# A change to a kernel

A Trainium2 kernel in raw Bass. Each change is traced through the code before it is run; then its result is given, and at the end why.

## The inputs

From the reference program:

~~~python
kernel_name = 'mk_gnn_preln_d4_gnn_r32_a3ace4'
~~~

The reference program's inputs, by name, type and shape:

~~~text
x: float32 [3125, 256]
src: int32 [53125]
dst: int32 [53125]
edge_attr_64: float32 [53125, 64]
edge_type_64: int32 [53125]
L0_gnn_eW1: float32 [576, 512]
L0_gnn_eb1: float32 [512]
L0_gnn_eW2: float32 [512, 256]
L0_gnn_eb2: float32 [256]
L0_gnn_nW1: float32 [512, 512]
L0_gnn_nb1: float32 [512]
L0_gnn_nW2: float32 [512, 256]
L0_gnn_nb2: float32 [256]
L0_gnn_ln_gamma: float32 [256]
L0_gnn_ln_beta: float32 [256]
L1_gnn_query_emb: float32 [256]
L1_gnn_Wq: float32 [256, 256]
L1_gnn_bq: float32 [256]
L1_gnn_Wk: float32 [256, 256]
L1_gnn_bk: float32 [256]
L1_gnn_Wv: float32 [256, 256]
L1_gnn_bv: float32 [256]
L1_gnn_rel_w: float32 [64, 64]
L1_gnn_Wo: float32 [256, 256]
L1_gnn_bo: float32 [256]
L1_gnn_gamma: float32 [256]
L1_gnn_beta: float32 [256]
L2_gnn_Wq: float32 [256, 256]
L2_gnn_bq: float32 [256]
L2_gnn_Wk: float32 [256, 256]
L2_gnn_bk: float32 [256]
L2_gnn_Wv: float32 [256, 256]
L2_gnn_bv: float32 [256]
L2_gnn_We: float32 [64, 256]
L2_gnn_be: float32 [256]
L2_gnn_bias: float32 [256]
L3_gnn_W: float32 [256, 256]
L3_gnn_att_src: float32 [256]
L3_gnn_att_dst: float32 [256]
L3_gnn_bias: float32 [256]
L3_gnn_W_ih: float32 [1024, 256]
L3_gnn_W_hh: float32 [1024, 256]
~~~

## The kernel

This version passes the check below. Parts that the changes do not touch are left out, as marked.

~~~python
import concourse.bass as bass
from concourse import mybir
from contextlib import ExitStack
import numpy as np
F32 = mybir.dt.float32
BF16 = mybir.dt.bfloat16
I32 = mybir.dt.int32
ALU = mybir.AluOpType
ACT = mybir.ActivationFunctionType
AX = mybir.AxisListType
P = 128
N_NODES = 3125
N_EDGES = 53125
D = 256
D2 = 2 * D
ED = 64
NB = -(-N_NODES // P)
NL = NB * P
QE = 4
NQ = -(-N_EDGES // QE)
EDGE_P = 125
EDGE_C = N_EDGES // EDGE_P
SPAN = 85
COLS = 17
HERE = 5
KEY_MAIN = 2.0
QUADS_MAX = NQ + NL + NB
UNROLL = 4
# ... lines 29 to 36 left out
REC = 16
R_SRC, R_REL, R_MASK, R_QUAD, R_BLOCK = 0, 4, 8, 12, 13
LANE = 9
SROW = ED + 4
XROW = D + 4
# ... lines 42 to 44 left out
    def sb(self, name, shape, dt=F32):
        return self.ctx.enter_context(self.nc.sbuf_tensor(f"{self.name}_{name}", shape, dt))
    def ps(self, name, shape, dt=F32):
        return self.ctx.enter_context(self.nc.psum_tensor(f"{self.name}_{name}", shape, dt))
    def sem(self, name):
        s = self.nc.alloc_semaphore(f"{self.name}_{name}")
        self.sems.append(s)
        return s
# ... lines 53 to 55 left out
class Chain:
    def __init__(self, eng, sem, base=0):
        self.eng, self.sem, self.base, self.n = eng, sem, base, 0
    def __call__(self, ins):
        self.n += 1
        ins.then_inc(self.sem, 1)
        self.eng.wait_ge(self.sem, self.base + self.n)
def bc(ap, axis, shape):
    return ap.unsqueeze(axis).broadcast_to(shape)
def blk(ap, b):
    v = ap[:, bass.ds(b, 1)]
    return v.rearrange("p a f -> p (a f)") if len(v.shape) == 3 else v
def first_steps(nc, S, A):
    with ExitStack() as ctx:
        ph = Phase(nc, ctx, "first")
        rows = ph.sb("rows", [SPAN, 2, EDGE_C // SPAN, EDGE_P], I32)
        rows_f = ph.sb("rows_f", [SPAN, 2, EDGE_C // SPAN, EDGE_P])
        ps = [ph.ps(f"ps{i}", [P, 512]) for i in range(2)]
        s_ld, s_iota, s_v, s_f, s_t = (ph.sem(n) for n in ("list_loaded", "iota_done", "dve_step", "rows_ready", "turned"))
# ... lines 75 to 96 left out
                step(dve.tensor_scalar(S["ident"][:, :], S["iota_c"][:, :], S["iota_p"][:, 0:1], None, ALU.is_equal))
# ... lines 98 to 106 left out
def rank_edges(nc, S, A):
    TURNS = EDGE_C // COLS
    with ExitStack() as ctx:
        ph = Phase(nc, ctx, "rank")
# ... lines 111 to 117 left out
        same = ph.sb("same", [EDGE_P, COLS, EDGE_P], BF16)
# ... lines 119 to 124 left out
        tot = ph.sb("tot", [P, NB])
        cum = ph.sb("cum", [P, NB])
        look = ph.sb("look", [EDGE_P, COLS, NB])
        W = EDGE_C * EDGE_P // 2
        flat = S["state"]
        oh_loT = flat[:, 0:W + 1].bitcast(BF16)[:, 0:2 * W + 1]
        HW = (EDGE_C * NB + 1) // 2
        before = [flat[:, W + 1 + h * HW:W + 1 + (h + 1) * HW].bitcast(BF16)[:, 0:EDGE_C * NB].rearrange("p (t n) -> p t n", n=NB)
                  for h in range(2)]
# ... lines 134 to 137 left out
        s_v, s_row, s_rused, s_oh, s_H, s_hist, s_deg, s_pre, s_L, s_lk, s_bf, s_a = (ph.sem(n) for n in (
            "dve_step", "row_loaded", "row_used", "onehot_ready", "hist_summed", "hist_copied", "deg_ready",
            "prefix_done", "lookup_done", "lookup_used", "before_ready", "constants_ready"))
        s_row = [s_row, ph.sem("row_loaded_b")]
        IN_A, IN_B = 7, 4
        with nc.Block() as block:
# ... lines 144 to 155 left out
            def _(pe):
                def histograms(t, h):
                    pe.wait_ge(s_oh, t + 1)
                    for j in range(COLS):
                        last = pe.matmul(psH[h][:, j * NB:(j + 1) * NB], oh_lo[:, j, :],
# ... lines 161 to 171 left out
                def lookup(g, h):
                    for j in range(COLS):
                        for i in range(2):
                            last = pe.matmul(psL[h][0:EDGE_P, j * NB:(j + 1) * NB],
# ... lines 176 to 193 left out
            def _(dve):
                step = Chain(dve, s_v)
                step(dve.tensor_copy(iota_b[:, :], S["iota_c"][:, :]))
                step(dve.tensor_scalar(tri_b[:, :], S["iota_c"][:, :], S["iota_p"][:, 0:1], None, ALU.is_lt))
# ... lines 198 to 207 left out
                def turn(t, h, half_turns):
# ... lines 209 to 270 left out
def sort_edges(nc, S, A):
    RING = 5
    TURNS = EDGE_C // (HERE * RING)
    with ExitStack() as ctx:
        ph = Phase(nc, ctx, "sort")
        row = ph.sb("row", [EDGE_P, RING, HERE, SROW])
        feat = ph.sb("feat", [EDGE_P, RING, HERE, ED])
# ... lines 278 to 281 left out
        s_row, s_pad, s_pd, s_v = (ph.sem(n) for n in ("rows_ready", "pad_ready", "pad_stored", "dve_step"))
        of = A["edge_attr_64"].rearrange("(t p) f -> p t f", p=EDGE_P)
        with nc.Block() as block:
# ... lines 285 to 294 left out
            def _(dve):
# ... lines 296 to 299 left out
                with dve.Fori(0, TURNS) as t:
                    step = Chain(dve, s_v, t * (3 * RING) + 1)
                    for k in range(RING):
                        at = bass.ds((t * RING + k) * HERE, HERE)
# ... lines 304 to 321 left out
def order_nodes(nc, S, A):
    with ExitStack() as ctx:
        ph = Phase(nc, ctx, "order")
# ... lines 325 to 334 left out
        W = PC * P
# ... lines 336 to 341 left out
        tot = ph.sb("tot", [P, NB])
# ... lines 343 to 365 left out
        s_iota, s_v, s_part, s_used = (ph.sem(n) for n in ("iota_done", "dve_step", "part_ready", "part_used"))
# ... lines 367 to 372 left out
        with nc.Block() as block:
# ... lines 374 to 431 left out
                dve.tensor_tensor(diag, bc(S["ident"][:, :], 1, [P, NB, P]),
                                  bc(key[:, :], 2, [P, NB, P]), ALU.mult).then_inc(s_diag, 1)
# ... lines 434 to 474 left out
            def _(pe):
# ... lines 476 to 491 left out
                for b in range(NB):
                    last = pe.matmul(pk[:, b * P:(b + 1) * P], S["ones"][:, :], diag[:, b, :], start=True, stop=True)
# ... lines 494 to 503 left out
def build_records(nc, S, A, i):
    with ExitStack() as ctx:
        ph = Phase(nc, ctx, f"rec{i}")
        GOT = (2 * QE, QE * SROW)[i]
        of = (A["edge_q"], S["sorted_d"].rearrange("(q e) f -> q (e f)", e=QE).bitcast(I32))[i]
# ... lines 509 to 520 left out
        rec = ph.sb("rec_w", [P, UNROLL, REC], I32)
        rec_f = rec[:, :, :].bitcast(F32)
        s_iota, s_bid, s_v, s_idx, s_got, s_rec, s_st = (ph.sem(n) for n in (
            "iota_done", "bids_loaded", "dve_step", "index_ready", "edges_gathered", "record_ready", "record_stored"))
        PRE = 1
        CH = 4 * 1 + 20
        with nc.Block() as block:
# ... lines 528 to 539 left out
            def _(pool):
                kw = dict(allow_small_or_imprecise_dtypes=True)
                pool.iota(place[:, :], [[1, UNROLL]], base=0, channel_multiplier=0, **kw).then_inc(s_iota, 1)
                pool.iota(slot[:, :, :], [[0, UNROLL], [1, QE]], base=0, channel_multiplier=0, **kw).then_inc(s_iota, 1)
                n = pool.value_load(S[f"turns{i}"][0:1, 0:1], min_val=1, max_val=NG_PAD // UNROLL)
                with pool.Fori(0, n) as t:
                    pool.wait_ge(s_idx, t + 1)
                    pool.nop(nofuse=True)
                    for k in range(UNROLL):
                        pool.indirect_dma_start(
                            out=got[:, k, :], out_offset=None, in_=of,
                            in_offset=bass.IndirectOffsetOnAxis(ap=quad_i[:, k:k + 1], axis=0)).then_inc(s_got, 16)
            @block.vector
            def _(dve):
                pre = Chain(dve, s_v)
                dve.wait_ge(s_iota, 2)
# ... lines 556 to 593 left out
    S = {}
    def sb(name, shape, dt=F32):
        S[name] = ctx.enter_context(nc.sbuf_tensor(name, shape, dt))
    def dram(name, shape, dt=F32):
        S[name] = nc.dram_tensor(name, shape, dt).ap()
# ... lines 599 to 604 left out
    sb("iota_c", [P, P])
    sb("iota_p", [P, 1])
    sb("ident", [P, P])
# ... lines 608 to 632 left out
def hold(eng, sem, value):
    eng.wait_ge(sem, value)
    eng.nop(nofuse=True)
# ... lines 636 to 658 left out
def fetch_nodes(nc, S, A):
    with ExitStack() as ctx:
        ph = Phase(nc, ctx, "fetch")
        row = ph.sb("row", [P, NB], I32)
        row_f = ph.sb("row_f", [P, NB])
        s_row, s_x, s_v = (ph.sem(n) for n in ("rows_ready", "x_loaded", "dve_step"))
        with nc.Block() as block:
# ... lines 666 to 672 left out
            def _(pool):
                pool.wait_ge(s_row, 1)
                for b in range(NB):
                    pool.indirect_dma_start(out=S["X"][:, b, :], out_offset=None, in_=A["x"][:, :],
                                            in_offset=bass.IndirectOffsetOnAxis(ap=row[:, b:b + 1], axis=0)).then_inc(s_x, 16)
                pool.wait_ge(s_x, 16 * NB)
        ph.close()
def make_tables(nc, S, A, layer):
    heads = (1, 4, 8, 1)[layer]
# ... lines 682 to 688 left out
    with ExitStack() as ctx:
        ph = Phase(nc, ctx, f"make{layer}")
# ... lines 691 to 698 left out
        row = ph.sb("row", [P, ROW])
        prod = ph.sb("prod", [P, D])
# ... lines 701 to 707 left out
        psT = ph.ps("psT", [P, 512])
# ... lines 709 to 711 left out
        s_w, s_v, s_var, s_root, s_wr, s_h, s_hst, s_T, s_hT, s_A, s_B, s_row, s_own, s_scat, s_dummy, s_wT, s_lr = (
            ph.sem(n) for n in ("weights_loaded", "dve_step", "var_ready", "root_ready", "weights_ready",
# ... lines 714 to 718 left out
        with nc.Block() as block:
            @block.sync
            def _(sp):
                def load(to, of):
                    sp.dma_start(to, of, allow_slow_non_contiguous=True).then_inc(s_w, 16)
# ... lines 724 to 748 left out
            def _(pool):
                pool.memset(last_row[:, :], LOW if layer == 0 else 0.0).then_inc(s_lr, 1)
                with pool.Fori(0, NB) as b:
                    hold(pool, s_row, b + 2)
                    pool.indirect_dma_start(out=tab[:, :], out_offset=bass.IndirectOffsetOnAxis(ap=idx[:, 0:1], axis=0),
                                            in_=row[:, :], in_offset=None).then_inc(s_scat, 16)
                pool.wait_ge(s_scat, 16 * NB)
            @block.scalar
            def _(act):
                take_root(act, stat, s_var, s_root, 1)
                act.wait_ge(s_h, 1)
                if layer == 1:
                    act.wait_ge(s_wr, 1)
                with act.Fori(0, NB) as b:
                    act.activation(hst[:, :], blk(S["H"], b), ACT.Copy).then_inc(s_hst, 1)
                    act.wait_ge(s_T, b + 1)
                    act.wait_ge(s_own, b + 1)
                    if layer == 1:
                        act.activation(hT[:, 0, :], psT[:, 0:P], ACT.Identity, bias=qe[:, 0:1])
                        act.activation(hT[:, 1, :], psT[:, P:D], ACT.Identity, bias=qe[:, 1:2]).then_inc(s_hT, 1)
                    else:
                        act.activation(hT[:, :, :], psT[:, 0:D].rearrange("p (c n) -> p c n", c=2), ACT.Copy).then_inc(s_hT, 1)
            @block.tensor
            def _(pe):
                pe.wait_ge(s_wr, 1)
                if gat:
                    for c in range(2):
                        for k in range(2):
                            last = pe.transpose(psW[:, (2 * k + c) * P:(2 * k + c + 1) * P], w_nat[:, c, k * P:(k + 1) * P], S["ident"][:, :])
                    last.then_inc(s_wT, 1)
                    pe.wait_ge(s_h, 1)
                with pe.Fori(0, NB) as b:
                    pe.wait_ge(s_hst, b + 1)
                    pe.transpose(psT[:, 0:P], hst[:, 0:P], S["ident"][:, :])
                    pe.transpose(psT[:, P:D], hst[:, P:D], S["ident"][:, :]).then_inc(s_T, 1)
# ... lines 784 to 792 left out
            def _(dve):
                step = Chain(dve, s_v)
                dve.wait_ge(s_w, 16 * n_loads + 16 * (layer == 2))
# ... lines 796 to 802 left out
                dve.nop().then_inc(s_wr, 1)
# ... lines 804 to 823 left out
                before = step.n
                with dve.Fori(0, NB) as b:
# ... lines 826 to 831 left out
                    elif not gat:
                        if layer == 1:
                            step(dve.tensor_tensor(row[:, :], psA[:, :], b_row[:, :], ALU.add))
                            dve.tensor_scalar(blk(S["big"], b)[:, D:D2], row[:, D:D2], empty[:, bass.ds(b, 1)], None, ALU.mult).then_inc(s_row, 1)
# ... lines 836 to 847 left out
                        dve.tensor_copy(blk(S["big"], b)[:, D:D2], row[:, 0:D])
# ... lines 849 to 857 left out
def edge_mlp(nc, S, A):
    with ExitStack() as ctx:
        ph = Phase(nc, ctx, "edge0")
        rec = ph.sb("rec", [P, UNROLL, REC], I32)
        feat = ph.sb("feat", [P, UNROLL, QE * ED])
        featT = ph.sb("featT", [P, 2, 2, P])
        ring = ph.sb("ring", [P, UNROLL, QE, D2])
        w_edge = ph.sb("w_edge", [P, D2])
        psT = [ph.ps(f"psT{i}", [P, 512]) for i in range(2)]
        psX = ph.ps("psX", [P, QE, D2])
        s_rec, s_done, s_feat = ([ph.sem(f"{n}{k}") for k in range(UNROLL)] for n in ("rec_loaded", "quad_done", "feat_loaded"))
        s_g = [[ph.sem(f"rows{k}_{h}") for h in range(2)] for k in range(UNROLL)]
        s_w, s_v, s_T, s_fT, s_x, s_xr = (ph.sem(n) for n in (
            "weights_loaded", "dve_step", "feat_turned", "featT_ready", "sums_ready", "sums_read"))
        turns = lambda eng: eng.value_load(S["turns0"][0:1, 0:1], min_val=1, max_val=NG_PAD // UNROLL)
        CH = UNROLL * QE
        with nc.Block() as block:
            @block.sync
            def _(sp):
                for h in range(2):
                    sp.dma_start(w_edge[h * ED:(h + 1) * ED, :], A["L0_gnn_eW1"][2 * D:2 * D + ED, :]).then_inc(s_w, 16)
                n = turns(sp)
                with sp.Fori(0, n) as t:
                    for k in range(UNROLL):
                        sp.wait_ge(s_done[k], t + 1)
                        sp.dma_start(rec[:, k, :], S["rec_d0"][bass.ds(t * UNROLL + k, 1), :, :].rearrange("a p f -> p (a f)")).then_inc(s_rec[k], 16)
            @block.gpsimd
            def _(pool):
                n = turns(pool)
                with pool.Fori(0, n) as t:
                    for k in range(UNROLL):
                        hold(pool, s_rec[k], (t + 1) * 16)
                        pool.indirect_dma_start(out=feat[:, k, :], out_offset=None, in_=A["feat_q"][:, :],
                                                in_offset=bass.IndirectOffsetOnAxis(ap=rec[:, k, R_QUAD:R_QUAD + 1], axis=0)).then_inc(s_feat[k], 16)
                        for s in range(QE):
                            pool.indirect_dma_start(out=ring[:, k, s, :], out_offset=None, in_=S["tab0"][:, :],
                                                    in_offset=bass.IndirectOffsetOnAxis(ap=rec[:, k, R_SRC + s:R_SRC + s + 1], axis=0)).then_inc(s_g[k][s // 2], 16)
            @block.scalar
            def _(act):
                act.nop().then_inc(s_fT, 1)
                n = turns(act)
                with act.Fori(0, n) as t:
                    for k in range(UNROLL):
                        act.wait_ge(s_T, t * UNROLL + (k + 1))
                        act.activation(featT[:, k % 2, :, :], psT[k % 2][:, 0:2 * P].rearrange("p (c n) -> p c n", c=2), ACT.Copy).then_inc(s_fT, 1)
            @block.tensor
            def _(pe):
                pe.wait_ge(s_w, 32)
                n = turns(pe)
                with pe.Fori(0, n) as t:
                    for k in range(UNROLL):
                        hold(pe, s_rec[k], (t + 1) * 16)
                        b = pe.value_load(rec[0:1, k, R_BLOCK:R_BLOCK + 1], min_val=0, max_val=NB - 1)
                        pe.wait_ge(s_feat[k], (t + 1) * 16)
                        pe.wait_ge(s_fT, t * UNROLL + (k + 1))
                        pe.transpose(psT[k % 2][:, 0:P], feat[:, k, 0:P], S["ident"][:, :])
                        pe.transpose(psT[k % 2][:, P:2 * P], feat[:, k, P:2 * P], S["ident"][:, :]).then_inc(s_T, 1)
                        pe.wait_ge(s_fT, t * UNROLL + (k + 2))
                        for s in range(QE):
                            if s % 2 == 0:
                                pe.wait_ge(s_xr, t * (2 * UNROLL) + (2 * k + s // 2 + 1))
                            lo = ED * (s % 2)
                            pe.matmul(psX[:, s, :], featT[lo:lo + ED, k % 2, s // 2, :], w_edge[lo:lo + ED, :], start=True, stop=False)
                            last = pe.matmul(psX[:, s, :], S["ident"][:, :], blk(S["big2"], b), start=False, stop=True)
                            if s % 2:
                                last.then_inc(s_x, 1)
            @block.vector
            def _(dve):
                dve.nop().then_inc(s_xr, 2)
                for k in range(UNROLL):
                    dve.nop().then_inc(s_done[k], 1)
                n = turns(dve)
                with dve.Fori(0, n) as t:
                    step = Chain(dve, s_v, t * CH)
                    for k in range(UNROLL):
                        hold(dve, s_rec[k], (t + 1) * 16)
                        b = dve.value_load(rec[0:1, k, R_BLOCK:R_BLOCK + 1], min_val=0, max_val=NB - 1)
                        for h in range(2):
                            dve.wait_ge(s_g[k][h], (t + 1) * 32)
                            dve.wait_ge(s_x, t * (2 * UNROLL) + (2 * k + h + 1))
                            both = ring[:, k, 2 * h:2 * h + 2, :]
                            dve.tensor_tensor(both, psX[:, 2 * h:2 * h + 2, :], both, ALU.add).then_inc(s_xr, 1)
                            dve.wait_ge(s_xr, t * (2 * UNROLL) + (2 * k + h + 3))
                            for s in (2 * h, 2 * h + 1):
                                step(dve.scalar_tensor_tensor(blk(S["big"], b), ring[:, k, s, :], 0.0, blk(S["big"], b), ALU.max, ALU.add))
                        dve.nop().then_inc(s_done[k], 1)
        ph.close()
def laid_out(inputs):
    a = {n: np.ascontiguousarray(v) for n, v in inputs.items()}
    pad = NQ * QE - N_EDGES
    src, rel, feat = a["src"], a.pop("edge_type_64"), a["edge_attr_64"]
    quads = lambda v: np.concatenate([v, np.zeros((pad,) + v.shape[1:], v.dtype)]).reshape(NQ, -1)
    a["edge_q"] = np.concatenate([quads(src), quads(rel)], axis=1)
    a["feat_q"] = quads(feat)
    return a
def update_nodes(nc, S, A):
    L = "L0_gnn_"
    with ExitStack() as ctx:
        ph = Phase(nc, ctx, "update")
        stat = ph.sb("stat", [P, 4, NB])
        wide = S["big2"][:, :, D:D2]
        Y = S["big2"][:, :, 0:D]
        sums = ph.sb("sums", [P, D2])
# ... lines 961 to 965 left out
        nW1 = ph.sb("nW1", [P, 4, D2])
# ... lines 967 to 972 left out
        psR, psH, psM, psU, psY = (ph.ps(n, [P, 512]) for n in ("psR", "psH", "psM", "psU", "psY"))
        s_w, s_v, s_var, s_root, s_deg, s_st, s_T, s_sT, s_M, s_mT, s_U, s_uT, s_Y, s_y = (
            ph.sem(n) for n in ("weights_loaded", "dve_step", "var_ready", "root_ready", "deg_ready",
                                "staged", "turned", "turned_copied", "agg_sums", "agg_copied", "up_sums",
                                "up_ready", "down_sums", "y_ready"))
        with nc.Block() as block:
            @block.sync
            def _(sp):
                chunks = lambda ap: ap.rearrange("(c p) n -> p c n", p=P)
                for to, of in ((eW2[:, :, :], chunks(A[L + "eW2"])), (nW1[:, :, :], chunks(A[L + "nW1"])),
# ... lines 983 to 987 left out
                    sp.dma_start(to, of, allow_slow_non_contiguous=True).then_inc(s_w, 16)
            @block.scalar
            def _(act):
                act.wait_ge(s_w, 16 * 9)
                with act.Fori(0, NB) as b:
                    act.activation(sums[:, :], blk(S["big"], b), ACT.Copy)
                    act.activation(hst[:, :], blk(S["H"], b), ACT.Copy).then_inc(s_st, 1)
                    act.wait_ge(s_T, b + 1)
                    act.activation(sumsT[:, :, :], psR[:, :].rearrange("p (c n) -> p c n", c=4), ACT.Copy)
                    act.activation(inT[:, 0:2, :], psH[:, 0:D].rearrange("p (c n) -> p c n", c=2), ACT.Copy).then_inc(s_sT, 1)
                    act.wait_ge(s_M, b + 1)
                    act.activation(inT[:, 2:4, :], psM[:, 0:D].rearrange("p (c n) -> p c n", c=2), ACT.Copy).then_inc(s_mT, 1)
                    act.wait_ge(s_U, b + 1)
                    for c in range(4):
                        last = act.activation(upT[:, c, :], psU[:, c * P:(c + 1) * P], ACT.Relu, bias=nb1[:, c:c + 1])
                    last.then_inc(s_uT, 1)
                take_root(act, stat, s_var, s_root, 1)
            @block.tensor
            def _(pe):
                pe.wait_ge(s_w, 16 * 9)
                pe.wait_ge(s_deg, 1)
                with pe.Fori(0, NB) as b:
                    pe.wait_ge(s_st, b + 1)
                    for c in range(4):
                        pe.transpose(psR[:, c * P:(c + 1) * P], sums[:, c * P:(c + 1) * P], S["ident"][:, :])
                    for c in range(2):
                        last = pe.transpose(psH[:, c * P:(c + 1) * P], hst[:, c * P:(c + 1) * P], S["ident"][:, :])
                    last.then_inc(s_T, 1)
                    pe.wait_ge(s_sT, b + 1)
                    for f in range(2):
                        to = psM[:, f * P:(f + 1) * P]
                        for c in range(4):
                            pe.matmul(to, eW2[:, c, f * P:(f + 1) * P], sumsT[:, c, :], start=(c == 0), stop=False)
                        last = pe.matmul(to, eb2[0:1, f * P:(f + 1) * P], blk(deg_row, b), start=False, stop=True)
                    last.then_inc(s_M, 1)
                    pe.wait_ge(s_mT, b + 1)
                    for f in range(4):
                        for c in range(4):
                            last = pe.matmul(psU[:, f * P:(f + 1) * P], nW1[:, c, f * P:(f + 1) * P], inT[:, c, :], start=(c == 0), stop=(c == 3))
                    last.then_inc(s_U, 1)
                    pe.wait_ge(s_uT, b + 1)
                    pe.wait_ge(s_y, b + 1)
                    for c in range(4):
                        last = pe.matmul(psY[:, 0:D], upT[:, c, :], nW2[:, c, :], start=(c == 0), stop=(c == 3))
                    last.then_inc(s_Y, 1)
            @block.vector
            def _(dve):
                step = Chain(dve, s_v)
                dve.wait_ge(s_w, 16 * 9)
                step(dve.tensor_copy(deg_row, deg_i[:, :].rearrange("a (b n) -> a b n", n=P)))
                dve.nop().then_inc(s_deg, 1)
                dve.nop().then_inc(s_y, 1)
                with dve.Fori(0, NB) as b:
                    dve.wait_ge(s_Y, b + 1)
                    dve.tensor_tensor(blk(Y, b), psY[:, 0:D], blk(S["H"], b), ALU.add).then_inc(s_y, 1)
                dve.wait_ge(s_y, NB + 1)
                row = lambda i: bc(rows[:, i, :], 1, [P, NB, D])
                step(dve.tensor_tensor(Y, Y, row(0), ALU.add))
                finish_layer(dve, step, S, Y, wide, stat, s_var, s_root, row(1), row(2))
        ph.close()
def finish_layer(dve, step, S, Y, wide, stat, s_var, s_root, gamma, beta):
    norm_begin(dve, step, Y, Y, stat, wide)
    dve.nop().then_inc(s_var, 1)
    dve.wait_ge(s_root, 1)
    norm_end(dve, step, Y, stat)
    step(dve.tensor_tensor(Y, Y, gamma, ALU.mult))
    step(dve.tensor_tensor(S["X"][:, :, :], S["X"][:, :, :], beta, ALU.add))
    step(dve.tensor_tensor(S["X"][:, :, :], S["X"][:, :, :], Y, ALU.add))
def attend(nc, S, A, layer):
    heads = (None, 4, 8)[layer]
    hd = D // heads
    ROWS = QE + 1
    with ExitStack() as ctx:
        ph = Phase(nc, ctx, f"edge{layer}")
        rec = ph.sb("rec", [P, UNROLL, REC], I32)
        FW = (None, ED, SROW)[layer]
        feat = ph.sb("feat", [P, UNROLL, QE, FW])
        PAIR = (None, 2, 1)[layer]
        TP = PAIR * ED
        featT = ph.sb("featT", [TP, 2, QE // PAIR, P])
# ... lines 1068 to 1088 stand in the diff
                for h in range(2):
                    if layer == 2:
                        sp.dma_start(w_edge[h * ED:(h + 1) * ED, :], A["L2_gnn_We"][:, :]).then_inc(s_w, 16)
                    else:
                        for i in range(heads):
                            sp.dma_start(w_edge[h * ED:(h + 1) * ED, i * hd:(i + 1) * hd], A["L1_gnn_rel_w"][:, :]).then_inc(s_w, 16)
                n = turns(sp)
                with sp.Fori(0, n) as t:
                    for k in range(UNROLL):
                        sp.wait_ge(s_done[k], t + 1)
# ... lines 1099 to 1175 stand in the diff
                n = turns(dve)
                with dve.Fori(0, n) as t:
                    step = Chain(dve, s_v, t * CH + PRE)
                    for k in range(UNROLL):
                        hold(dve, s_rec[k], (t + 1) * 16)
# ... lines 1181 to 1213 stand in the diff
    with ExitStack() as ctx:
        ph = Phase(nc, ctx, "project")
        stat = ph.sb("stat", [P, 4, NB])
        Y, wide = S["big2"][:, :, 0:D], S["big2"][:, :, D:D2]
        msg = ph.sb("msg", [P, D])
        msgT = ph.sb("msgT", [P, 2, P])
        Wo = ph.sb("Wo", [P, 2, D])
        rows = ph.sb("rows", [P, 3, D])
        rl = ph.sb("rl", [P, NB, heads])
        psT, psY = ph.ps("psT", [P, 512]), ph.ps("psY", [P, 512])
        s_w, s_v, s_var, s_root, s_n, s_st, s_T, s_mT, s_Y, s_y = (ph.sem(n) for n in (
            "weights_loaded", "dve_step", "var_ready", "root_ready", "normalised", "staged", "turned",
            "turned_copied", "out_sums", "y_ready"))
        with nc.Block() as block:
            @block.sync
            def _(sp):
                sp.dma_start(Wo[:, :, :], A[L + "Wo"].rearrange("(c p) n -> p c n", p=P)).then_inc(s_w, 16)
                for i, n in enumerate(("bo", "gamma", "beta")):
                    sp.dma_start(rows[:, i, :], rows_of(A[L + n], D)).then_inc(s_w, 16)
            @block.scalar
            def _(act):
                act.wait_ge(s_n, 1)
                with act.Fori(0, NB) as b:
                    act.activation(msg[:, :], blk(S["big"], b)[:, D:D2], ACT.Copy).then_inc(s_st, 1)
                    act.wait_ge(s_T, b + 1)
                    act.activation(msgT[:, :, :], psT[:, 0:D].rearrange("p (c n) -> p c n", c=2), ACT.Copy).then_inc(s_mT, 1)
                take_root(act, stat, s_var, s_root, 1)
            @block.tensor
            def _(pe):
                pe.wait_ge(s_w, 64)
                with pe.Fori(0, NB) as b:
                    pe.wait_ge(s_st, b + 1)
                    for c in range(2):
                        last = pe.transpose(psT[:, c * P:(c + 1) * P], msg[:, c * P:(c + 1) * P], S["ident"][:, :])
                    last.then_inc(s_T, 1)
                    pe.wait_ge(s_mT, b + 1)
                    pe.wait_ge(s_y, b + 1)
                    for c in range(2):
                        last = pe.matmul(psY[:, 0:D], msgT[:, c, :], Wo[:, c, :], start=(c == 0), stop=(c == 1))
                    last.then_inc(s_Y, 1)
            @block.vector
            def _(dve):
                step = Chain(dve, s_v)
                step(dve.reciprocal(rl[:, :, :], S["l"][:, :, 0:heads]))
                acc = all_heads(S["big"][:, :, D:D2], heads)
                step(dve.tensor_tensor(acc, acc, bc(rl[:, :, :], 3, [P, NB, heads, D // heads]), ALU.mult))
                dve.nop().then_inc(s_n, 1)
                dve.nop().then_inc(s_y, 1)
                with dve.Fori(0, NB) as b:
                    dve.wait_ge(s_Y, b + 1)
                    dve.tensor_tensor(blk(Y, b), psY[:, 0:D], blk(S["H"], b), ALU.add).then_inc(s_y, 1)
                dve.wait_ge(s_y, NB + 1)
                dve.wait_ge(s_w, 64)
                row = lambda i: bc(rows[:, i, :], 1, [P, NB, D])
                step(dve.tensor_tensor(Y, Y, row(0), ALU.add))
                finish_layer(dve, step, S, Y, wide, stat, s_var, s_root, row(1), row(2))
        ph.close()
def share_softmax(nc, S, A):
    heads = 8
    with ExitStack() as ctx:
        ph = Phase(nc, ctx, "share")
        mx = ph.sb("mx", [P, heads])
        mcol = ph.sb("mcol", [heads, 1])
        mcols = ph.sb("mcols", [heads, P])
        mall = ph.sb("mall", [P, heads])
        sc = ph.sb("sc", [P, NB, heads])
        ls = ph.sb("ls", [P, NB, heads])
        lsum = ph.sb("lsum", [P, heads])
        rz = ph.sb("rz", [P, heads])
        bias = ph.sb("bias", [P, D])
        ps1, ps2, ps3 = (ph.ps(f"ps{i}", [P, 512]) for i in range(3))
        s_w, s_v, s_mx, s_mt, s_col, s_all, s_d, s_e, s_l, s_z = (ph.sem(n) for n in (
            "bias_loaded", "dve_step", "max_ready", "max_turned", "col_ready", "max_spread", "diff_ready",
            "exp_ready", "sum_ready", "sum_spread"))
        with nc.Block() as block:
            @block.sync
            def _(sp):
                sp.dma_start(bias[:, :], rows_of(A["L2_gnn_bias"], D)).then_inc(s_w, 16)
            @block.scalar
            def _(act):
                act.wait_ge(s_d, 1)
                act.activation(sc[:, :, :], sc[:, :, :], ACT.Exp).then_inc(s_e, 1)
            @block.tensor
            def _(pe):
                pe.wait_ge(s_mx, 1)
                pe.transpose(ps1[0:heads, 0:P], mx[:, :], S["ident"][:, :]).then_inc(s_mt, 1)
                pe.wait_ge(s_col, 1)
                pe.matmul(ps2[:, 0:heads], mcols[:, :], S["ident"][0:heads, 0:heads], start=True, stop=True).then_inc(s_all, 1)
# ... lines 1302 to 1304 left out
            def _(dve):
                step = Chain(dve, s_v)
                step(dve.tensor_reduce(mx[:, :], S["m"][:, :, 0:heads].rearrange("p b h -> p h b"), AX.X, ALU.max))
                dve.nop().then_inc(s_mx, 1)
                dve.wait_ge(s_mt, 1)
                step(dve.tensor_reduce(mcol[:, :], ps1[0:heads, 0:P], AX.X, ALU.max))
                step(dve.tensor_scalar(mcols[:, :], S["ones"][0:heads, :], mcol[:, 0:1], None, ALU.mult))
# ... lines 1312 to 1314 left out
                step(dve.tensor_tensor(sc[:, :, :], S["m"][:, :, 0:heads], bc(mall[:, :], 1, [P, NB, heads]), ALU.subtract))
                dve.nop().then_inc(s_d, 1)
                dve.wait_ge(s_e, 1)
                step(dve.tensor_tensor(ls[:, :, :], S["l"][:, :, 0:heads], sc[:, :, :], ALU.mult))
                step(dve.tensor_reduce(lsum[:, :], ls[:, :, :].rearrange("p b h -> p h b"), AX.X, ALU.add))
# ... lines 1320 to 1322 left out
                step(dve.tensor_tensor(sc[:, :, :], sc[:, :, :], bc(rz[:, :], 1, [P, NB, heads]), ALU.mult))
                acc = all_heads(S["big"][:, :, D:D2], heads)
                step(dve.tensor_tensor(acc, acc, bc(sc[:, :, :], 3, [P, NB, heads, D // heads]), ALU.mult))
                X = S["X"][:, :, :]
                step(dve.tensor_tensor(X, X, S["big"][:, :, D:D2], ALU.add))
                dve.wait_ge(s_w, 16)
                step(dve.tensor_tensor(X, X, bc(bias[:, :], 1, [P, NB, D]), ALU.add))
        ph.close()
def gat_edges(nc, S, A):
    ROWS = QE + 1
    with ExitStack() as ctx:
        ph = Phase(nc, ctx, "edge3")
        rec = ph.sb("rec", [P, UNROLL, REC], I32)
        ring = ph.sb("ring", [P, UNROLL, QE, XROW])
        cat = ph.sb("cat", [P, ROWS])
        wgt = ph.sb("wgt", [P, ROWS])
        tot = ph.sb("tot", [P, 1])
        s_rec, s_done, s_g = ([ph.sem(f"{n}{k}") for k in range(UNROLL)] for n in ("rec_loaded", "quad_done", "rows_loaded"))
        s_v, s_cat, s_exp = (ph.sem(n) for n in ("dve_step", "scores_ready", "weights_ready"))
        turns = lambda eng: eng.value_load(S["turns0"][0:1, 0:1], min_val=1, max_val=NG_PAD // UNROLL)
        CH = 13 * UNROLL
        with nc.Block() as block:
            @block.sync
            def _(sp):
                n = turns(sp)
                with sp.Fori(0, n) as t:
                    for k in range(UNROLL):
                        sp.wait_ge(s_done[k], t + 1)
                        sp.dma_start(rec[:, k, :], S["rec_d0"][bass.ds(t * UNROLL + k, 1), :, :].rearrange("a p f -> p (a f)")).then_inc(s_rec[k], 16)
            @block.gpsimd
            def _(pool):
                n = turns(pool)
                with pool.Fori(0, n) as t:
                    for k in range(UNROLL):
                        hold(pool, s_rec[k], (t + 1) * 16)
                        for s in range(QE):
                            pool.indirect_dma_start(out=ring[:, k, s, :], out_offset=None, in_=S["tab3"][:, :],
                                                    in_offset=bass.IndirectOffsetOnAxis(ap=rec[:, k, R_SRC + s:R_SRC + s + 1], axis=0)).then_inc(s_g[k], 16)
            @block.scalar
            def _(act):
                n = turns(act)
                with act.Fori(0, n) as t:
                    for k in range(UNROLL):
                        act.wait_ge(s_cat, t * UNROLL + (k + 1))
                        act.activation(wgt[:, :], cat[:, :], ACT.Exp).then_inc(s_exp, 1)
            @block.vector
            def _(dve):
                for k in range(UNROLL):
                    dve.nop().then_inc(s_done[k], 1)
                n = turns(dve)
                with dve.Fori(0, n) as t:
                    step = Chain(dve, s_v, t * CH)
                    for k in range(UNROLL):
                        hold(dve, s_rec[k], (t + 1) * 16)
                        b = dve.value_load(rec[0:1, k, R_BLOCK:R_BLOCK + 1], min_val=0, max_val=NB - 1)
                        mask = rec[:, k, R_MASK:R_MASK + QE].bitcast(F32)
                        m, l = S["m"][:, bass.ds(b, 1), 0], S["l"][:, bass.ds(b, 1), 0]
                        acc = blk(S["big"], b)[:, D:D2]
                        dve.wait_ge(s_g[k], (t + 1) * 16 * QE)
                        step(dve.tensor_scalar(cat[:, 0:QE], ring[:, k, :, D], S["adst"][:, bass.ds(b, 1)], None, ALU.add))
                        step(dve.scalar_tensor_tensor(cat[:, 0:QE], cat[:, 0:QE], 0.2, cat[:, 0:QE], ALU.mult, ALU.max))
                        step(dve.tensor_tensor(cat[:, 0:QE], cat[:, 0:QE], mask, ALU.add))
                        step(dve.tensor_scalar(cat[:, QE:ROWS], m, 0.0, None, ALU.add))
                        dve.nop(nofuse=True)
                        step(dve.tensor_reduce(m, cat[:, :], AX.X, ALU.max))
                        step(dve.tensor_scalar(cat[:, :], cat[:, :], m, None, ALU.subtract))
                        dve.nop().then_inc(s_cat, 1)
                        dve.wait_ge(s_exp, t * UNROLL + (k + 1))
                        step(dve.tensor_reduce(tot[:, :], wgt[:, 0:QE], AX.X, ALU.add))
                        step(dve.scalar_tensor_tensor(l, l, wgt[:, QE:ROWS], tot[:, :], ALU.mult, ALU.add))
                        step(dve.tensor_scalar(acc, acc, wgt[:, QE:ROWS], None, ALU.mult))
                        for s in range(QE):
                            step(dve.scalar_tensor_tensor(acc, ring[:, k, s, 0:D], wgt[:, s:s + 1], acc, ALU.mult, ALU.add))
                        dve.nop().then_inc(s_done[k], 1)
                    assert step.n == CH, step.n
        ph.close()
def gate_nodes(nc, S, A, out):
    L = "L3_gnn_"
    GATES = (0, 2, 3)
    with ExitStack() as ctx:
        ph = Phase(nc, ctx, "gate")
# ... lines 1404 to 1413 left out
        psT, psA, psB = (ph.ps(n, [P, 512]) for n in ("psT", "psA", "psB"))
        s_w, s_v, s_wT, s_wc, s_n, s_st, s_T, s_hT, s_A, s_g, s_c, s_t, s_res, s_out = (ph.sem(n) for n in (
# ... lines 1416 to 1418 left out
        with nc.Block() as block:
            @block.sync
            def _(sp):
                sp.dma_start(bias[:, :], rows_of(A[L + "bias"], D)).then_inc(s_w, 16)
                for i, g in enumerate(GATES):
                    sp.dma_start(w_nat[:, 2 * i:2 * i + 2, :], A[L + "W_ih"][g * D:(g + 1) * D, :].rearrange("(c p) n -> p c n", p=P)).then_inc(s_w, 16)
            @block.gpsimd
            def _(pool):
                with pool.Fori(0, NB) as b:
                    hold(pool, s_res, b + 1)
                    pool.indirect_dma_start(out=out[:, :], out_offset=bass.IndirectOffsetOnAxis(ap=idx[:, 0:1], axis=0),
                                            in_=res[:, :], in_offset=None, bounds_check=N_NODES - 1, oob_is_err=False).then_inc(s_out, 16)
                pool.wait_ge(s_out, 16 * NB)
            @block.scalar
            def _(act):
                act.wait_ge(s_n, 1)
                with act.Fori(0, NB) as b:
                    act.activation(hb[:, :], blk(S["big"], b)[:, D:D2], ACT.Tanh).then_inc(s_st, 1)
                    act.wait_ge(s_T, b + 1)
                    act.activation(hbT[:, :, :], psT[:, 0:D].rearrange("p (c n) -> p c n", c=2), ACT.Copy).then_inc(s_hT, 1)
# ... lines 1439 to 1446 left out
            def _(pe):
                pe.wait_ge(s_w, 64)
                for i in range(6):
                    for k in range(2):
                        last = pe.transpose(psW[i // 2][:, ((i % 2) * 2 + k) * P:((i % 2) * 2 + k + 1) * P], w_nat[:, i, k * P:(k + 1) * P], S["ident"][:, :])
                last.then_inc(s_wT, 1)
                pe.wait_ge(s_wc, 1)
                with pe.Fori(0, NB) as b:
                    pe.wait_ge(s_st, b + 1)
                    for c in range(2):
                        last = pe.transpose(psT[:, c * P:(c + 1) * P], hb[:, c * P:(c + 1) * P], S["ident"][:, :])
                    last.then_inc(s_T, 1)
# ... lines 1459 to 1461 left out
                    for c in range(2):
                        last = pe.matmul(psB[:, 0:D], hbT[:, c, :], wT[:, c, D2:3 * D], start=(c == 0), stop=(c == 1))
                    last.then_inc(s_A, 1)
            @block.vector
            def _(dve):
                step = Chain(dve, s_v)
                dve.wait_ge(s_w, 64)
# ... lines 1469 to 1473 left out
                acc = S["big"][:, :, D:D2]
# ... lines 1475 to 1477 left out
                before = step.n
                with dve.Fori(0, NB) as b:
# ... lines 1480 to 1487 left out
                    dve.tensor_tensor(res[:, :], cell[:, :], blk(S["X"], b), ALU.add).then_inc(s_res, 1)
# ... lines 1489 to 1492 left out
        S = shared(nc, ctx)
# ... lines 1494 to 1526 left out
~~~

## The check

Each version is built for the chip and then run in the instruction-level simulator with its race detector on. The run must end, and the outputs must be finite and agree with the reference within bounds. A version can fail by a data race, a semaphore race, a deadlock, NaN or inf, wrong values, a read of memory that it has not written, or a refusal by the build. The simulator fills memory that was never written with NaN and refuses most reads of bytes that still belong to an earlier tile.

## Change 1, to the kernel above

~~~diff
--- before.py
+++ after.py
@@ -1068,21 +1068,20 @@
         ring = ph.sb("ring", [P, UNROLL, QE, D2])
         w_edge = ph.sb("w_edge", [P, D])
         prod = ph.sb("prod", [P, QE, D])
-        cat = ph.sb("cat", [P, ROWS, heads])
-        wgt = ph.sb("wgt", [P, ROWS, heads])
+        cat = ph.sb("cat", [P, 2, ROWS, heads])
+        wgt = ph.sb("wgt", [P, 2, ROWS, heads])
         tot = ph.sb("tot", [P, heads])
         psT = [ph.ps(f"psT{i}", [P, 512]) for i in range(2)]
-        psX = ph.ps("psX", [P, QE, D2])
-        psV = ph.ps("psV", [P, 512])
+        psX = [ph.ps(f"psX{i}", [P, QE, D]) for i in range(2)]
         s_rec, s_done, s_feat, s_g = ([ph.sem(f"{n}{k}") for k in range(UNROLL)] for n in (
             "rec_loaded", "quad_done", "feat_ready", "rows_loaded"))
-        s_w, s_v, s_T, s_fT, s_x, s_xr, s_cat, s_exp, s_wv, s_pv, s_wr, s_iota = (ph.sem(n) for n in (
+        s_w, s_v, s_T, s_fT, s_x, s_xr, s_cat, s_exp, s_wr = (ph.sem(n) for n in (
             "weights_loaded", "dve_step", "feat_turned", "featT_ready", "keys_ready", "keys_read",
-            "scores_ready", "weights_ready", "values_weighted", "values_summed", "w_edge_ready", "ring_cleared"))
+            "scores_ready", "weights_ready", "w_edge_ready"))
         turns = lambda eng: eng.value_load(S[f"turns{layer - 1}"][0:1, 0:1], min_val=1, max_val=NG_PAD // UNROLL)
-        CH = 12 * UNROLL
+        CH = 11 * UNROLL
         FEAT_INC = 1 if layer == 1 else 16
-        PRE = 3 + (layer == 1)
+        PRE = 4 + (layer == 1)
         with nc.Block() as block:
             @block.sync
             def _(sp):
@@ -1099,77 +1098,94 @@
                         sp.dma_start(rec[:, k, :], S[f"rec_d{layer - 1}"][bass.ds(t * UNROLL + k, 1), :, :].rearrange("a p f -> p (a f)")).then_inc(s_rec[k], 16)
             @block.gpsimd
             def _(pool):
+                def features(k):
+                    if layer == 2:
+                        pool.indirect_dma_start(out=feat[:, k, :, :].rearrange("p s f -> p (s f)"), out_offset=None,
+                                                in_=S["sorted_d"].rearrange("(q e) f -> q (e f)", e=QE),
+                                                in_offset=bass.IndirectOffsetOnAxis(ap=rec[:, k, R_QUAD:R_QUAD + 1], axis=0)).then_inc(s_feat[k], 16)
+                    else:
+                        for s in range(QE):
+                            last = pool.tensor_scalar(feat[:, k, s, :], S["iota_c"][:, 0:ED], rec[:, k, R_REL + s:R_REL + s + 1].bitcast(F32), None, ALU.is_equal)
+                        last.then_inc(s_feat[k], 1)
                 n = turns(pool)
                 with pool.Fori(0, n) as t:
                     for k in range(UNROLL):
                         hold(pool, s_rec[k], (t + 1) * 16)
-                        if layer == 2:
-                            pool.indirect_dma_start(out=feat[:, k, :, :].rearrange("p s f -> p (s f)"), out_offset=None,
-                                                    in_=S["sorted_d"].rearrange("(q e) f -> q (e f)", e=QE),
-                                                    in_offset=bass.IndirectOffsetOnAxis(ap=rec[:, k, R_QUAD:R_QUAD + 1], axis=0)).then_inc(s_feat[k], 16)
-                        else:
-                            for s in range(QE):
-                                last = pool.tensor_scalar(feat[:, k, s, :], S["iota_c"][:, 0:ED], rec[:, k, R_REL + s:R_REL + s + 1].bitcast(F32), None, ALU.is_equal)
-                            last.then_inc(s_feat[k], 1)
+                        features(k)
                         for s in range(QE):
                             pool.indirect_dma_start(out=ring[:, k, s, :], out_offset=None, in_=S[f"tab{layer}"][:, :],
                                                     in_offset=bass.IndirectOffsetOnAxis(ap=rec[:, k, R_SRC + s:R_SRC + s + 1], axis=0)).then_inc(s_g[k], 16)
+                hold(pool, s_done[0], n + 1)
+                features(0)
             @block.scalar
             def _(act):
+                def copy_features(t, k, buf):
+                    act.wait_ge(s_T, t * UNROLL + (k + 1))
+                    act.activation(featT[:, buf, :, :], psT[buf][0:TP, 0:QE // PAIR * P].rearrange("p (c n) -> p c n", n=P), ACT.Copy).then_inc(s_fT, 1)
                 act.nop().then_inc(s_fT, 1)
+                act.nop().then_inc(s_exp, 1)
                 n = turns(act)
+                copy_features(0, 0, 0)
                 with act.Fori(0, n) as t:
                     for k in range(UNROLL):
-                        act.wait_ge(s_T, t * UNROLL + (k + 1))
-                        act.activation(featT[:, k % 2, :, :], psT[k % 2][0:TP, 0:QE // PAIR * P].rearrange("p (c n) -> p c n", n=P), ACT.Copy).then_inc(s_fT, 1)
+                        copy_features(t, k + 1, (k + 1) % 2)
                         act.wait_ge(s_cat, t * UNROLL + (k + 1))
-                        act.activation(wgt[:, :, :], cat[:, :, :], ACT.Exp).then_inc(s_exp, 1)
+                        act.activation(wgt[:, k % 2, :, :], cat[:, k % 2, :, :], ACT.Exp).then_inc(s_exp, 1)
             @block.tensor
             def _(pe):
-                def sum_values(k, t, prev):
-                    pe.wait_ge(s_wv, t * UNROLL + (k + 1))
-                    before = (prev - 1) % UNROLL
-                    pe.wait_ge(s_done[before], t + (2 if k >= 2 else 1))
-                    for s in range(QE):
-                        last = pe.matmul(psV[:, 0:D], S["ident"][:, :], ring[:, prev, s, D:D2], start=(s == 0), stop=(s == QE - 1))
-                    last.then_inc(s_pv, 1)
+                def turn_features(turn, t, k, buf, at):
+                    pe.wait_ge(s_feat[at], turn * FEAT_INC)
+                    hold(pe, s_fT, t * UNROLL + (k if k else 1))
+                    for c in range(QE // PAIR):
+                        slots = feat[:, at, 2 * c:2 * c + 2, :] if PAIR == 2 else feat[:, at, c, 0:ED]
+                        last = pe.transpose(psT[buf][0:TP, c * P:(c + 1) * P], slots, S["ident"][:, :])
+                    last.then_inc(s_T, 1)
                 pe.wait_ge(s_wr, 1)
                 n = turns(pe)
+                turn_features(1, 0, 0, 0, 0)
                 with pe.Fori(0, n) as t:
                     for k in range(UNROLL):
-                        pe.wait_ge(s_feat[k], (t + 1) * FEAT_INC)
-                        pe.wait_ge(s_fT, t * UNROLL + (k + 1))
-                        for c in range(QE // PAIR):
-                            slots = feat[:, k, 2 * c:2 * c + 2, :] if PAIR == 2 else feat[:, k, c, 0:ED]
-                            last = pe.transpose(psT[k % 2][0:TP, c * P:(c + 1) * P], slots, S["ident"][:, :])
-                        last.then_inc(s_T, 1)
+                        nxt = (k + 1) % UNROLL
+                        turn_features(t + (1 if nxt else 2), t, k + 1, (k + 1) % 2, nxt)
                         pe.wait_ge(s_g[k], (t + 1) * 16 * QE)
                         pe.wait_ge(s_fT, t * UNROLL + (k + 2))
                         pe.wait_ge(s_xr, t * UNROLL + (k + 1))
                         for s in range(QE):
                             lo = ED * (s % PAIR)
-                            pe.matmul(psX[:, s, 0:D], featT[lo:lo + ED, k % 2, s // PAIR, :], w_edge[lo:lo + ED, :], start=True, stop=False)
-                            last = pe.matmul(psX[:, s, 0:D], S["ident"][:, :], ring[:, k, s, 0:D], start=False, stop=True)
+                            pe.matmul(psX[k % 2][:, s, :], featT[lo:lo + ED, k % 2, s // PAIR, :], w_edge[lo:lo + ED, :], start=True, stop=False)
+                            last = pe.matmul(psX[k % 2][:, s, :], S["ident"][:, :], ring[:, k, s, 0:D], start=False, stop=True)
                         last.then_inc(s_x, 1)
-                        sum_values(k, t, (k - 1) % UNROLL)
-                sum_values(0, n, UNROLL - 1)
             @block.vector
             def _(dve):
                 def block_of(k):
                     return dve.value_load(rec[0:1, k, R_BLOCK:R_BLOCK + 1], min_val=0, max_val=NB - 1)
-                def add_values(step, k, t, prev):
-                    hold(dve, s_pv, t * UNROLL + (k + 1))
-                    acc = blk(S["big"], block_of(prev))[:, D:D2]
-                    dve.tensor_tensor(acc, psV[:, 0:D], acc, ALU.add).then_inc(s_done[prev], 1)
+                def values(step, t, k, at):
+                    hold(dve, s_exp, t * UNROLL + (k + 1))
+                    w = wgt[:, at % 2, :, :]
+                    v = ring[:, at, :, D:D2]
+                    b = block_of(at)
+                    acc = blk(S["big"], b)[:, D:D2]
+                    acc_h = acc.rearrange("p (h d) -> p h d", h=heads)
+                    l = blk(S["l"], b)[:, 0:heads]
+                    vals = v.rearrange("p s (h d) -> p s h d", h=heads)
+                    dve.tensor_tensor(l, l, w[:, QE, :], ALU.mult)
+                    dve.tensor_tensor(vals, vals, bc(w[:, 0:QE, :], 3, [P, QE, heads, hd]), ALU.mult)
+                    step(dve.tensor_reduce(tot[:, :], w[:, 0:QE, :].rearrange("p r h -> p h r"), AX.X, ALU.add))
+                    step(dve.tensor_tensor(v[:, 0:2, :], v[:, 0:2, :], v[:, 2:4, :], ALU.add))
+                    dve.tensor_tensor(acc_h, acc_h, bc(w[:, QE, :], 2, [P, heads, hd]), ALU.mult)
+                    dve.tensor_tensor(l, l, tot[:, :], ALU.add)
+                    step(dve.tensor_tensor(v[:, 0, :], v[:, 0, :], v[:, 1, :], ALU.add))
+                    step(dve.tensor_tensor(acc, acc, v[:, 0, :], ALU.add))
+                    dve.nop().then_inc(s_done[at], 1)
                 pre = Chain(dve, s_v)
                 dve.wait_ge(s_w, 32 if layer == 2 else 32 * heads)
                 pre(dve.memset(rec[:, UNROLL - 1, :], 0))
                 pre(dve.memset(ring[:, UNROLL - 1, :, D:D2], 0.0))
-                pre(dve.nop())
+                pre(dve.memset(wgt[:, 1, 0:QE, :], 0.0))
+                pre(dve.memset(wgt[:, 1, QE, :], 1.0))
                 if layer == 1:
                     pre(dve.tensor_scalar(w_edge[:, :], w_edge[:, :], 0.2, None, ALU.mult))
                 dve.nop().then_inc(s_wr, 1)
-                dve.nop().then_inc(s_wv, 1)
                 dve.nop().then_inc(s_xr, 1)
                 for k in range(UNROLL - 1):
                     dve.nop().then_inc(s_done[k], 1)
@@ -1181,33 +1197,23 @@
                         b = block_of(k)
                         mask = rec[:, k, R_MASK:R_MASK + QE].bitcast(F32)
                         dve.wait_ge(s_x, t * UNROLL + (k + 1))
-                        dve.tensor_tensor(prod[:, :, :], psX[:, :, 0:D], bc(blk(S["big"], b)[:, 0:D], 1, [P, QE, D]), ALU.mult).then_inc(s_xr, 1)
+                        score, m = cat[:, k % 2, :, :], blk(S["m"], b)[:, 0:heads]
+                        dve.tensor_scalar(score[:, QE, :], m, 0.0, None, ALU.add)
+                        dve.tensor_tensor(prod[:, :, :], psX[k % 2][:, :, :], bc(blk(S["big"], b)[:, 0:D], 1, [P, QE, D]), ALU.mult).then_inc(s_xr, 1)
                         dve.wait_ge(s_xr, t * UNROLL + (k + 2))
-                        step(dve.tensor_reduce(cat[:, 0:QE, :].rearrange("p s h -> p (s h)"),
+                        step(dve.tensor_reduce(score[:, 0:QE, :].rearrange("p s h -> p (s h)"),
                                                prod[:, :, :].rearrange("p s (h d) -> p (s h) d", d=hd), AX.X, ALU.add))
-                        step(dve.tensor_tensor(cat[:, 0:QE, :], cat[:, 0:QE, :], bc(mask, 2, [P, QE, heads]), ALU.add))
-                        m = blk(S["m"], b)[:, 0:heads]
-                        l = blk(S["l"], b)[:, 0:heads]
-                        step(dve.tensor_scalar(cat[:, QE, :], m, 0.0, None, ALU.add))
+                        step(dve.tensor_tensor(score[:, 0:QE, :], score[:, 0:QE, :], bc(mask, 2, [P, QE, heads]), ALU.add))
                         dve.nop(nofuse=True)
-                        step(dve.tensor_reduce(m, cat[:, :, :].rearrange("p r h -> p h r"), AX.X, ALU.max))
-                        step(dve.tensor_tensor(cat[:, :, :], cat[:, :, :], bc(m, 1, [P, ROWS, heads]), ALU.subtract))
+                        step(dve.tensor_reduce(m, score.rearrange("p r h -> p h r"), AX.X, ALU.max))
+                        step(dve.tensor_tensor(score, score, bc(m, 1, [P, ROWS, heads]), ALU.subtract))
                         dve.nop().then_inc(s_cat, 1)
-                        add_values(step, k, t, (k - 1) % UNROLL)
-                        dve.wait_ge(s_exp, t * UNROLL + (k + 1))
-                        vals = ring[:, k, :, D:D2].rearrange("p s (h d) -> p s h d", h=heads)
-                        dve.tensor_tensor(vals, vals, bc(wgt[:, 0:QE, :], 3, [P, QE, heads, hd]), ALU.mult).then_inc(s_wv, 1)
-                        step(dve.tensor_reduce(tot[:, :], wgt[:, 0:QE, :].rearrange("p r h -> p h r"), AX.X, ALU.add))
-                        step(dve.tensor_tensor(l, l, wgt[:, QE, :], ALU.mult))
-                        step(dve.tensor_tensor(l, l, tot[:, :], ALU.add))
-                        prev = (k - 1) % UNROLL
-                        dve.wait_ge(s_done[prev], t + (2 if prev < k else 1))
-                        acc = blk(S["big"], b)[:, D:D2].rearrange("p (h d) -> p h d", h=heads)
-                        step(dve.tensor_tensor(acc, acc, bc(wgt[:, QE, :], 2, [P, heads, hd]), ALU.mult))
+                        values(step, t, k, (k - 1) % UNROLL)
                     while step.n < CH:
                         step(dve.nop())
                     assert step.n == CH, step.n
-                add_values(None, 0, n, UNROLL - 1)
+                step = Chain(dve, s_v, n * CH + PRE)
+                values(step, n, 0, UNROLL - 1)
         ph.close()
 def project_out(nc, S, A):
     L, heads = "L1_gnn_", 4
~~~

### Trace

1. Hunks in order.
 - Allocations: `cat` and `wgt` gain a 2-deep axis. `psX` becomes two `[P, QE, D]` tensors and `psV` goes. Semaphores s_wv, s_pv and s_iota go. CH becomes 11*UNROLL and PRE becomes 4 or 5.
 - Pool: `features(k)` is factored out, with one extra call after the loop behind `hold(pool, s_done[0], n + 1)`.
 - Activation: one copy runs before the loop, then copy k+1 precedes exp k; s_exp gets a first nop.
 - PE: transposes run one quad ahead, `sum_values` is gone and psX alternates.
 - DVE: `values` runs one quad late and replaces `add_values`; two wgt memsets are added; the score row QE is written earlier; an epilogue uses base `n * CH + PRE`.

2. PSUM space. Each psX is 4*256*4 = 4096 B, two banks, so two take 4 banks and psT takes 2: 6 of 8. It was 4+2+1 = 7. A matmul output of 256 fp32 stays inside one bank. SBUF grows by at most 2*(5*8*4) = 320 B per partition.

3. Does packing s=0 and s=1 into one bank break accumulation? The order is s0 start, s0 stop, s1 start, s1 stop. The Trainium skill's PSUM page says the first matmul's flag clears bits, not data, over the bank. Group s0 is complete when s1 clears, so its data stays. Groups are never open together.

4. Row tiles in that bank: with PAIR 2, s0 uses rows 0-63 and s1 uses rows 64-127. The PSUM page warns of different row tiles writing one bank at the same time. Between the two half-row matmuls stands `S["ident"]` with all 128 rows, which uses both row groups. The half tiles are therefore not adjacent; a small doubt remains about half tile against full tile, a pair the printed edge_mlp also has within one bank. For PAIR 1 every lo is 0.

5. s_T and s_fT, with quad number g = 4t+k. The nop gives s_fT 1, and the copy of quad j gives j+2. The prologue transpose waits `s_feat[0]` >= INC and s_fT >= 1, writes psT[0], and makes s_T 1. Copy 0 waits s_T >= 1.
 - Body g=0: the transpose of quad 1 waits s_fT >= 1 and fills psT[1]; copy 1 waits s_T >= 2; the matmul waits s_fT >= 2, which is copy 0.
 - Body g=1: the transpose of quad 2 into psT[0] waits s_fT >= 2, copy 0 done.
 - In general the transpose of g+1 waits for copy g-1, the last reader of that psT. Copy g+1 overwrites featT[(g+1)%2], last read by matmuls g-1. These precede the transpose on PE, and the skill's TensorE page says matmuls complete in program order.

6. Last trip: t=n-1, k=3 gives nxt=0 and turn n+1, so PE needs s_feat[0] = (n+1)*FEAT_INC. Pool's loop supplies n, and the epilogue one more after s_done[0] >= n+1. s_done[0] starts at 1 and gains one in body k=1 of each of n turns, reaching n+1 before body (n-1,3). rec[0] still holds the last record, since SP has finished, so the extra feature work reads valid data. The old feat[0] was read by transposes finished before s_x. The extra psT[0] result is copied (s_T reaches 4n+1, `copy_features(t, 4, 0)` waits exactly that) and never used.

7. Is there a cycle? Exp g follows copy g+1 on Activation, and copy g+1 needs feat of g+1.
 - For slot 3 of turn t, the record needs s_done[3] >= t+1, given by `values` in body (t,0). That needs exp 4t-1, hence copy 4t, hence feat[0] of turn t, which needs s_done[0] >= t+1 from body (t-1,1). Nothing points forward.
 - For slot 0 of turn t+1, s_done[0] >= t+2 comes from body (t,1), which needs exp 4t and copy 4t+1, whose feat[1] needs s_done[1] >= t+1 from body (t-1,2).
 - First trip: slots 0-2 have a nop each, and slot 3 is released by the dummy `values` at g=0, which waits s_exp >= 1 from the nop. No cycle.

8. Dummy quad: at=3 uses wgt[:, 1], set to 0.0 and 1.0, ring[:, 3, :, D:D2] set to 0.0, and rec[3] zero, so block 0. It gives l*1+0 and acc*1+0. The pre chain waits on every memset. The gather into ring[3] and the load of rec[3] come after s_done[3]. Pre steps number 4, plus 1 for layer 1, equal to PRE.

9. psX: s_xr is 1 from the nop and prod j makes j+2. PE at g waits g+1, so prod g-1 is done; psX[g%2] was last read by prod g-2. DVE waits s_x >= g+1 before reading. When PE runs ahead it writes the other pair of banks, so there is no collision.

10. wgt and cat. Exp g writes wgt[g%2] after s_cat >= g+1. That nop follows body g-1, whose `values` was the reader of quad g-2 and ended on a waited step. Score g overwrites cat[g%2] after body g-1 waited s_exp >= g, which is exp g-2. Both close.

11. DVE instructions in `values` without an increment: are their results read too early? The skill warns that same-engine program order does not make a read after write safe.
 - `l * w` and `vals * w` are followed by the waited tot step. DVE is strict FIFO on the PSUM page, so tot's completion covers both before `v[:, 0:2, :]` is added.
 - `acc_h * w` and `l + tot` are followed by the waited `v0 + v1` before acc is read.
 - The last waited step covers `l + tot` before the s_done nop.
 - The score row QE copy of m is covered by the s_xr wait on prod, and m's writer was waited in the previous body.

12. Counts: 4 steps in the body and 4 in `values` give 32 of CH 44, padded by nops, so the assert holds. The next base is t*44+PRE. The epilogue base n*44+PRE matches, with s_exp >= 4n+1 against a total of 1+4n. rec[3] and ring[3] keep the last quad.

13. Algebra and shapes. Quad g's wgt row QE is exp(m_old - m_new), and `values` runs in quad order, so each rescale meets the l and acc of the previous quad even when m is one quad ahead. v is `[P,4,256]`, and the halves add 2+2, then 1+1. prod has a single PSUM input. The renamed semaphore tuple has 9 names for 9 variables, and no printed line uses a removed one.

14. No fault was found. The riskiest new access is PE's read of feat[0] after Pool's extra `features(0)`, closed by `hold(pool, s_done[0], n + 1)` and the turn n+1 wait. The remaining doubt is the row tiles sharing a bank and the unfenced DVE pairs, both covered above. The forecast is a pass.

Verdict before the run: it passes the check (chance of passing: 86 in 100).

### Result

The version failed with a data race.

~~~text
PsumBankConflict: PSUM bank conflict (core 0): PE WRITE(edge1_psX0) and the earlier PE WRITE(edge1_psX0) both use PSUM bank 2, partitions 0-31, and nothing orders them: the earlier instruction is PE instruction #4232 and engine PE is only synchronized with PE instructions through #4229. PSUM collision: two Tensor Engine matmuls from different row tiles (stationary operands at SBUF partitions 0 and 64, tiling mode 64x128) write the same PSUM bank quadrant (partitions 0-127 and 0-127) without ordering. The PE array runs different row tiles of one tiling mode concurrently; on trn2 this is NRT error 1004 (PSUM_COLLISION) at 4 or more fp32 columns per matmul and silently wrong sums at 1-2 columns.
Prior Instruction I-4951 :  PE Matmult wait:S[edge1_keys_read]>=R[PE_tmp_4936] out=[dt.float32@edge1_psX0_set:[[1024, 128], [1, 256]]] in=[dt.float32@edge1_w_edge_set:[[256, 64], [1, 256]], dt.float32@edge1_featT_set:[[512, 64], [1, 128]]] start_tensor_calc=True stop_tensor_calc=False tile_size=(64, 128) tile_position=(0, 0) 
Current Instruction I-4953 :  PE Matmult out=[dt.float32@edge1_psX0_set+256:[[1024, 128], [1, 256]]] in=[dt.float32@edge1_w_edge_set+16384:[[256, 64], [1, 256]], dt.float32@edge1_featT_set+32768:[[512, 64], [1, 128]]] start_tensor_calc=True stop_tensor_calc=False tile_size=(64, 128) tile_position=(64, 0) 
~~~

## Trying a fix

The message sets the s=0 and s=1 edge matmuls of `edge1_psX0` against each other: `tile_position` (0, 0) and (64, 0), outputs 256 fp32 apart, bank 2. PE #4232 is unordered, since PE is synchronized only through #4229. The line `psX = [ph.ps(f"psX{i}", [P, QE, D]) for i in range(2)]` set it off: a slot shrank from 2 KiB to 1 KiB, so slots 0,1 and 2,3 share banks, while `lo = ED * (s % PAIR)` alternates row tiles. Step 4 trusted the identity matmul between them, but to the checker queue order is no fence between different row tiles of one mode in one bank and quadrant. Each bank must receive one row tile. Four banks per buffer would need 8 plus psT's 2. Pairing features (0,2) and (1,3) instead gives slots 0,1 rows 0-63 and slots 2,3 rows 64-127. `edge_mlp` keeps one slot per bank.

~~~diff
--- before.py
+++ after.py
@@ -1106,5 +1106,5 @@
                     else:
                         for s in range(QE):
-                            last = pool.tensor_scalar(feat[:, k, s, :], S["iota_c"][:, 0:ED], rec[:, k, R_REL + s:R_REL + s + 1].bitcast(F32), None, ALU.is_equal)
+                            last = pool.tensor_scalar(feat[:, k, 2 * (s % 2) + s // 2, :], S["iota_c"][:, 0:ED], rec[:, k, R_REL + s:R_REL + s + 1].bitcast(F32), None, ALU.is_equal)
                         last.then_inc(s_feat[k], 1)
                 n = turns(pool)
@@ -1152,6 +1152,6 @@
                         pe.wait_ge(s_xr, t * UNROLL + (k + 1))
                         for s in range(QE):
-                            lo = ED * (s % PAIR)
-                            pe.matmul(psX[k % 2][:, s, :], featT[lo:lo + ED, k % 2, s // PAIR, :], w_edge[lo:lo + ED, :], start=True, stop=False)
+                            lo = ED * (s // (QE // PAIR))
+                            pe.matmul(psX[k % 2][:, s, :], featT[lo:lo + ED, k % 2, s % (QE // PAIR), :], w_edge[lo:lo + ED, :], start=True, stop=False)
                             last = pe.matmul(psX[k % 2][:, s, :], S["ident"][:, :], ring[:, k, s, 0:D], start=False, stop=True)
                         last.then_inc(s_x, 1)
~~~

In layer 1 slots 0 to 3 go to feature places 0, 2, 1, 3, so slot s lies in chunk s % 2 at rows 64*(s // 2), where the matmul now reads it. Each psX bank then sees one half-row tile. Layer 2 keeps lo = 0 and chunk s. No count or space changes. The remaining risk is a later fault in `values` or the prefetch, since the run stopped at the first psX pair; a pass is likely. Chance of passing: 86 in 100.

The patched version passed the check.

The pass confirms the bank conflict and shows no second fault behind it; the patched version was not run on a chip. The patch cures the fault: regrouping slots keeps both psX buffers and adds no wait. Neither hunk was run alone. "Each bank must receive one row tile" is too strong: synchronisation between the two would also do, and the full-row identity matmuls still write every bank.

## Why change 1 failed

The Trainium skill's PSUM page decides it: two TensorE writes from different row tiles of one tiling mode need synchronisation before they reach one bank and quadrant. Before the change, `psX` was `[P, QE, D2]`, 512 fp32 per slot, so each slot had its own bank. The page gives the unordered pair error 1004 at 4 or more columns. Whether the full-row matmul between them prevents the overlap on a chip is not settled.

The trace in hindsight. Step 4 went wrong. It found the pair and quoted the right warning, then closed it with "The half tiles are therefore not adjacent". That assumed that a matmul over all 128 rows orders the two half-row ones, and step 4 cited no rule for such an exception.

The step also leaned on edge_mlp, where a half tile and a full tile do share a bank. It did not note that `psX = ph.ps("psX", [P, QE, D2])` gives each slot its own bank there, so half tiles at partitions 0 and 64 never share one.

Step 2 had the deciding arithmetic, two banks for four slots, but used it only for space. Step 14 then listed the pair as covered. The recounts in steps 6 and 12 hold: turn n+1 is supplied, and 32 steps are padded to 44.

To carry over. When a change packs PSUM outputs more tightly, list for each bank the row tiles (operand start partitions) that write it; two different row tiles of one mode that write one bank and quadrant need synchronisation, and a full-row matmul issued between them did not satisfy the checker here.
